# A change to a kernel

A Trainium2 kernel in raw Bass. Each change is traced through the code before it is run; then its result is given, and at the end why.

## The inputs

From the reference program:

~~~python
kernel_name = 'mk_perceiver_d2_seqx_r4_9baca3'
~~~

The reference program's inputs, by name, type and shape:

~~~text
x: float32 [1, 128, 256]
ctx_1024: float32 [1, 12544, 256]
mask_BxSxS2_bf1: bool [1, 128, 12544]
L0_xattn_Wq: float32 [256, 256]
L0_xattn_Wkv: float32 [256, 512]
L0_xattn_Wo: float32 [256, 256]
L0_attn_Wq: float32 [256, 768]
L0_attn_Wk: float32 [256, 768]
L0_attn_Wv: float32 [256, 1536]
L0_attn_Wg: float32 [256, 1536]
L0_attn_Wo: float32 [1536, 256]
L0_attn_conv_q: float32 [768, 4]
L0_attn_conv_k: float32 [768, 4]
L0_attn_conv_v: float32 [1536, 4]
L0_attn_Wgk: float32 [256, 12]
L0_attn_Wb: float32 [256, 12]
L0_attn_b_b: float32 [12]
L0_attn_A_log: float32 [12]
L0_attn_dt_bias: float32 [12]
L0_attn_g_norm_weight: float32 [128]
L0_ffn_router_w: float32 [8, 256]
L0_ffn_router_b: float32 [8]
L0_ffn_expert_w: float32 [8, 256, 256]
L0_ffn_expert_b: float32 [8, 256]
L1_xattn_Wq: float32 [256, 256]
L1_xattn_bq: float32 [256]
L1_xattn_Wk: float32 [256, 256]
L1_xattn_bk: float32 [256]
L1_xattn_Wv: float32 [256, 256]
L1_xattn_bv: float32 [256]
L1_attn_Wqkv: float32 [768, 256]
L1_attn_Wout: float32 [256, 256]
L1_attn_Wgate: float32 [256, 256]
L1_attn_bgate: float32 [256]
L1_attn_decay_param: float32 [16]
L1_ffn_Wg: float32 [256, 8]
L1_ffn_bg: float32 [8]
L1_ffn_We: float32 [8, 256, 256]
L1_ffn_be: float32 [8, 256]
~~~

## The kernel

This version passes the check below. Parts that the changes do not touch are left out, as marked.

~~~python
from contextlib import ExitStack
import concourse.bass as bass
from concourse import mybir
F32 = mybir.dt.float32
BF16 = mybir.dt.bfloat16
U8 = mybir.dt.uint8
ALU = mybir.AluOpType
ACT = mybir.ActivationFunctionType
AX = mybir.AxisListType
P = 128
D = 256
DC = D // P
# ... lines 13 to 40 left out
GH = 4
# ... lines 42 to 44 left out
E = 8
HL, DL = 16, 16
def build(nc, a, out):
# ... lines 48 to 50 left out
    def S(name):
        if name not in sems:
            sems[name] = nc.alloc_semaphore(name)
        return sems[name]
# ... lines 55 to 64 left out
    def nth(name):
        counts[name] = counts.get(name, 0) + 1
        return counts[name]
    def bc(ap, axis, shape):
        return ap.unsqueeze(axis).to_broadcast(shape)
    def wcols(w, c=DC):
        return w.rearrange("(c p) n -> p c n", c=c)
    def sb(st, name, shape, dt=F32):
        return st.enter_context(nc.sbuf_tensor(name, shape, dt))
# ... lines 74 to 79 left out
    with ctx:
        psum = ctx.enter_context(nc.psum_tensor("bank", [P, 8, 512], F32))
        bank = [psum[:, i, :] for i in range(8)]
        bankb = [b.bitcast(BF16) for b in bank]
        keep = ctx.enter_context(ExitStack())
        xres = sb(keep, "xres", [P, D])
        ident = sb(keep, "ident", [P, P])
# ... lines 87 to 93 left out
        stats = sb(keep, "stats", [P, 6])
        mv = sb(keep, "mv", [P, 2])
        rstd = sb(keep, "rstd", [P, 1])
        xn = sb(keep, "xn", [P, D])
        hT = sb(keep, "hT", [P, DC, P])
        def ln_dve(dve, tag):
            dve.bn_stats(stats[:], xres[:]).then_inc(S(tag + "_stats"), 1)
            dve.wait_ge(S(tag + "_stats"), nth(tag + "_stats"))
            dve.bn_aggr(mv[:], stats[:]).then_inc(S(tag + "_var"), 1)
            dve.wait_ge(S(tag + "_var"), nth(tag + "_var"))
            dve.wait_ge(S(tag + "_rstd"), 2)
            dve.tensor_scalar(xn[:], xres[:], mv[:, 0:1], rstd[:, 0:1], ALU.subtract, ALU.mult).then_inc(S(tag + "_xn"), 1)
            dve.wait_ge(S(tag + "_xn"), nth(tag + "_xn"))
# ... lines 107 to 117 left out
        def spin(pe, b, n):
            for _ in range(n):
                pe.matmul(bank[b][:, 0:P], ident[:], ident[:], start=True, stop=True)
# ... lines 121 to 317 left out
        with nc.Block() as block:
# ... lines 319 to 420 left out
            def _(pe):
# ... lines 422 to 510 left out
                def step(c, s, n, plan=PE0):
# ... lines 512 to 532 left out
            def _(dve):
# ... lines 534 to 570 left out
                def rescale(c, s):
                    dve.wait_ge(S("acc0"), 4 * c + 1)
                    dve.wait_ge(S("f0"), c + 1)
                    dve.tensor_tensor(acc0[:], acc0[:], bc(f0[:, s, :], 2, [P, H0, D0 + 1]), ALU.mult).then_inc(S("acc0"), 1)
                    for half in range(2):
                        dve.wait_ge(S("acc0"), 4 * c + 2 + half)
                        dve.tensor_tensor(acc0[:, :, D0], acc0[:, :, D0], den0[:, s, :, half],
                                          ALU.add).then_inc(S("acc0"), 1)
                    dve.wait_ge(S("ob0"), c + 1)
                    dve.tensor_tensor(acc0[:, :, 0:D0], acc0[:, :, 0:D0],
                                      bank[OB][:, 0:D].rearrange("p (h d) -> p h d", h=H0),
                                      ALU.add).then_inc(S("acc0"), 1)
                def penalty(c, s, n):
# ... lines 584 to 586 left out
                    dve.tensor_scalar(pen0[:], mask0[:, s], MASKED, -MASKED, ALU.mult,
                                      ALU.add).then_inc(S("pen0"), 1)
# ... lines 589 to 607 left out
                def step(c, s, n):
# ... lines 609 to 619 left out
                def last(c, s, n):
# ... lines 621 to 628 left out
            def _(act):
                first_scalar(act)
                def side(op, c, s, n):
# ... lines 632 to 639 left out
                    elif op[0] == "W":
                        act.wait_ge(S("WT1_psum"), 1)
                        act.copy(WTq[:].rearrange("p k o -> p (k o)"), bank[OB]).then_inc(S("WT1"), 1)
# ... lines 643 to 670 left out
                    elif op[0] == "F":
                        act.wait_ge(S("dm0"), c + 1)
                        act.activation(f0[:, s, :], dm0[:, s, :], ACT.Exp).then_inc(S("f0"), 1)
                def exps(c, s, half, h):
# ... lines 675 to 678 left out
                def take_exps(t):
                    act.wait_ge(S("pt0"), t + 1)
                    act.wait_ge(S("pv0"), CT * (NCH - 1))
                    act.copy(pT0[:, t].rearrange("p h q -> p (h q)"), bank[SX[t % 4]][:]).then_inc(S("pTa0"), 1)
                def read_out(c):
                    act.wait_ge(S("pv0"), CT * (c + 1))
                    act.wait_ge(S("acc0"), 4 * c + 1)
                    act.copy(ots0[:], bank[OT][:, 0:H0 // 2 * P]).then_inc(S("ots0"), 1)
                for op in ACT0[1:5] + ("W0",) + ACT0[5:]:
                    side(op, 0, 0, 0)
                def step(c, s, n):
# ... lines 690 to 697 left out
                def last(c, s, n):
# ... lines 699 to 748 left out
        def b4(i):
            return bank[i][:].rearrange("p (h t) -> p h t", h=GH)
# ... lines 751 to 755 left out
        with nc.Block() as block:
# ... lines 757 to 764 left out
            def _(pool):
# ... lines 766 to 770 left out
                def add_taps(g):
# ... lines 772 to 774 left out
                    pool.tensor_tensor(c, t[3], t[2], ALU.add).then_inc(S("tapsum"), 1)
                    pool.wait_ge(S("tapsum"), nth("tapsum"))
                    pool.tensor_tensor(c, c, t[1], ALU.add).then_inc(S("tapsum"), 1)
                    pool.wait_ge(S("tapsum"), nth("tapsum"))
                    pool.tensor_tensor(c, c, t[0], ALU.add).then_inc(S("convp"), 1)
# ... lines 780 to 786 left out
                pool.tensor_tensor(DT[:], Ec[:], bc(tri[:], 1, [P, NH, P]), ALU.mult).then_inc(S("DT"), 1)
# ... lines 788 to 792 left out
                pool.tensor_tensor(sg[:], sg[:], bc(gnw[:], 1, [P, NH, DV]), ALU.mult).then_inc(S("sgw"), 1)
# ... lines 794 to 797 left out
            def _(dve):
# ... lines 799 to 802 left out
                dve.reciprocal(rd0[:], rd0[:]).then_inc(S("o0step"), 1)
# ... lines 804 to 807 left out
                dve.tensor_tensor(o3, acc0[:, :, 0:D0], bc(rd0[:], 2, [P, H0, D0]), ALU.mult).then_inc(S("o0"), 1)
                dve.wait_ge(S("o0"), nth("o0"))
                dve.wait_ge(S("x1_psum"), 1)
                dve.tensor_tensor(xres[:], xres[:], bank[6][:, 0:D], ALU.add).then_inc(S("x1"), 1)
# ... lines 812 to 814 left out
                dve.tensor_tensor(gz[:], bank[7][:, 0:2 * NH], gbias[:], ALU.add).then_inc(S("gstep"), 1)
# ... lines 816 to 825 left out
                dve.tensor_scalar(ge[:], ge[:], 1.0, None, ALU.add).then_inc(S("ge1"), 1)
                dve.wait_ge(S("ge1"), nth("ge1"))
                dve.reciprocal(beta[:], ge[:, NH:]).then_inc(S("beta"), 1)
                dve.wait_ge(S("beta"), nth("beta"))
                dve.wait_ge(S("softplus"), 1)
                dve.tensor_tensor(gp[:], gp[:], ge[:, 0:NH], ALU.add).then_inc(S("gstep"), 1)
# ... lines 832 to 835 left out
                dve.tensor_tensor(R[:], bc(tri[:], 1, [P, NH, P]), bc(gk[:], 2, [P, NH, P]), ALU.mult).then_inc(S("R"), 1)
# ... lines 837 to 852 left out
                dve.tensor_scalar(nk[:], bank[ZB[0]][:, 0:NH], 1e-6, None, ALU.add).then_inc(S("nk"), 1)
                dve.wait_ge(S("nk"), 1)
                dve.reciprocal(ck[:], nk[:]).then_inc(S("ck"), 1)
                dve.wait_ge(S("ck"), 1)
                dve.tensor_tensor(ck[:], ck[:], beta[:], ALU.mult).then_inc(S("ck"), 1)
                for g in range(NG):
# ... lines 859 to 862 left out
                    dve.tensor_tensor(U[:, hb(g)], AT[:, hb(g)], bc(level[:, 0], 1, [P, GH, P]), ALU.mult).then_inc(S("Ustep"), 1)
                    dve.wait_ge(S("Ustep"), g + 1)
                    dve.tensor_tensor(U[:, hb(g)], U[:, hb(g)], bc(ident[:], 1, [P, GH, P]), ALU.add).then_inc(S("U1"), 1)
                    dve.wait_ge(S("U1"), g + 1)
                    dve.transpose(X[:, hb(g)], U[:, hb(g)]).then_inc(S("X1"), 1)
                def values_rows(g):
                    dve.wait_ge(S("vT"), g + 1)
                    dve.tensor_tensor(vt[:, hb(g)], b4(SIDE[g]), bc(rk[:, hb(g)], 2, [P, GH, P]), ALU.mult).then_inc(S("vt"), 1)
# ... lines 871 to 873 left out
                for n in range(1, NL + 1):
                    for g in range(NG):
# ... lines 876 to 879 left out
                        dve.tensor_tensor(Z[:, hb(g)], b4(ZB[g]), bc(level[:, n], 1, [P, GH, P]), ALU.mult).then_inc(S("Z"), 1)
                    if n == NL:
                        query_rows(2)
                    for g in range(NG):
                        dve.wait_ge(S("XZ"), NG * (n - 1) + g + 1)
                        if n < NL:
                            if n == 1:
                                dve.wait_ge(S("X1"), g + 1)
                            dve.tensor_tensor(X[:, hb(g)], X[:, hb(g)], b4(XB[g]), ALU.subtract).then_inc(S("X"), 1)
                        else:
                            dve.wait_ge(S("U"), NG * (NL - 2) + g + 1)
                            dve.tensor_tensor(U[:, hb(g)], U[:, hb(g)], b4(XB[g]), ALU.subtract).then_inc(S("U5"), 1)
                    if n == 3:
                        dve.wait_ge(S("n2q"), 1)
                        dve.tensor_scalar(tq[:], bank[SIDE[0]][:, 0:NH], 1e-6, DV * LN_EPS * DK, ALU.add, ALU.mult).then_inc(S("tq"), 1)
# ... lines 895 to 901 left out
                for g in range(NG):
                    dve.wait_ge(S("dmm"), g + 1)
                    dve.wait_ge(S("w"), g + 1)
                    dve.tensor_tensor(w[HALF:, hb(g)], w[HALF:, hb(g)], b4(ZB[g])[HALF:], ALU.subtract).then_inc(S("dl"), 1)
                dve.wait_ge(S("sgw"), 1)
                dve.wait_ge(S("tq"), 1)
                def normalised(g):
                    dve.wait_ge(S("og"), g + 1)
                    dve.wait_ge(S("rms"), g + 1)
                    dve.tensor_tensor(oh[:, hb(g)], oh[:, hb(g)], bc(ss[:, hb(g)], 2, [P, GH, DV]), ALU.mult).then_inc(S("on"), 1)
                for g in range(NG):
                    dve.wait_ge(S("osq"), g + 1)
                    dve.tensor_reduce(ss[:, hb(g)], Z[:, hb(g)], AX.X, ALU.add).then_inc(S("ss"), 1)
                    dve.wait_ge(S("ss"), 2 * g + 1)
                    dve.tensor_tensor(ss[:, hb(g)], ss[:, hb(g)], tq[:, hb(g)], ALU.add).then_inc(S("ss"), 1)
                    dve.tensor_tensor(oh[:, hb(g)], b4(XB[g]), sg[:, hb(g)], ALU.mult).then_inc(S("og"), 1)
# ... lines 918 to 921 left out
                dve.tensor_tensor(xres[:], xres[:], bank[SIDE[0]][:, 0:D], ALU.add).then_inc(S("x2"), 1)
                dve.wait_ge(S("x2"), nth("x2"))
            @block.scalar
            def _(act):
# ... lines 926 to 933 left out
                def keep_rows(g):
                    b0, n = GROUPS[g]
                    act.wait_ge(S("cproj"), g + 1)
                    act.copy(xpad[:, b0:b0 + n, TAPS - 1:], b4(GBANK[g])[:, 0:n]).then_inc(S("qcopy"), 1)
# ... lines 938 to 952 left out
                def gate(g):
                    act.wait_ge(S("gproj"), g + 1)
                    act.activation(sg[:, hb(g)], b4(SIDE[g]), ACT.Silu).then_inc(S("sg"), 1)
# ... lines 956 to 966 left out
                act.copy(oT0[:].rearrange("p k t -> p (k t)"), bank[7][:, 0:D]).then_inc(S("o0T"), 1)
# ... lines 968 to 971 left out
                act.activation(nA[:], nA[:], ACT.Exp).then_inc(S("nA"), 1)
                act.wait_ge(S("ge_in"), 1)
                act.activation(ge[:], ge[:], ACT.Exp).then_inc(S("ge"), 1)
# ... lines 975 to 986 left out
                for g in range(NG):
                    act.wait_ge(S("dsum"), g + 1)
                    act.activation(Ek[:, hb(g)], b4(DB[g]), ACT.Exp).then_inc(S("Ek"), 1)
# ... lines 990 to 1020 left out
                for g in range(NG):
                    act.wait_ge(S("wmm"), g + 1)
                    act.copy(w[:, hb(g)], b4(XB[g])).then_inc(S("w"), 1)
                for g in range(NG):
                    act.wait_ge(S("zmm"), g + 1)
                    act.copy(Z[HALF:, hb(g)], b4(ZB[g])[HALF:]).then_inc(S("z"), 1)
                for g in range(NG):
                    act.wait_ge(S("omm"), g + 1)
                    act.activation(Z[:, hb(g)], b4(XB[g]), ACT.Square).then_inc(S("osq"), 1)
                def expert(i):
                    act.wait_ge(S("e0T_psum"), i + 1)
                    act.copy(eT0[:, :, i, :], bank[EBANK[i]][:].rearrange("p (k o) -> p k o", k=DC)).then_inc(S("e0T"), 1)
                for i in range(4):
                    expert(i)
                for g in range(NG):
                    act.wait_ge(S("oT_psum"), g + 1)
                    act.copy(oT[:, hb(g)], b4(ZB[g])).then_inc(S("oT"), 1)
# ... lines 1038 to 1043 left out
            def _(pe):
# ... lines 1045 to 1051 left out
                def project(g):
                    b0, n = GROUPS[g]
                    for j in range(n):
                        b = b0 + j
                        for k in range(DC):
                            ins = pe.matmul(bank[GBANK[g]][:, j * P:(j + 1) * P], Wc[:, k, b * P:(b + 1) * P], hT[:, k, :],
                                            start=(k == 0), stop=(k == DC - 1))
                    ins.then_inc(S("cproj"), 1)
                def gate(g):
                    for k in range(DC):
                        ins = pe.matmul(bank[SIDE[g]][:], hT[:, k, :], Wg[:, k, g * 512:(g + 1) * 512],
# ... lines 1063 to 1091 left out
                spin(pe, 4, 2)
                pe.wait_ge(S("o0"), 1)
                for k in range(DC):
                    ins = pe.transpose(bank[7][:, k * P:(k + 1) * P], o0[:, k * P:(k + 1) * P], ident[:])
# ... lines 1096 to 1104 left out
                spin(pe, 3, 2)
                pe.wait_ge(S("ln1_hT"), 1)
                pe.wait_ge(S("gw_in"), 16 * GW_LOADS)
                for k in range(DC):
                    ins = pe.matmul(bank[7][:, 0:2 * NH], hT[:, k, :], Wgb[:, k, :], start=(k == 0), stop=(k == DC - 1))
# ... lines 1110 to 1122 left out
                spin(pe, 2, 5)
# ... lines 1124 to 1199 left out
                def expert(i):
                    if i in (2, 3, 7):
                        pe.wait_ge(S("e0T"), EFREED[i])
                    if EBANK[i] in XB and i < 7:
                        pe.wait_ge(S("og"), XB.index(EBANK[i]) + 1)
                    for k in range(DC):
                        for c in range(DC):
                            ins = pe.transpose(bank[EBANK[i]][:, (k * DC + c) * P:(k * DC + c + 1) * P],
                                               ew[:, i * DC + c, k * P:(k + 1) * P], ident[:])
                    ins.then_inc(S("e0T_psum"), 1)
                pe.wait_ge(S("ew0_in"), 16)
                for i in range(4):
                    expert(i)
                for g in range(NG):
                    pe.wait_ge(S("on"), g + 1)
                    heads(g, ZB[g], lambda h: oh[:, h], None, "oT_psum", True)
                    if g == 0:
                        expert(4)
                        expert(5)
                    if g:
                        into_rows(g - 1)
                into_rows(NG - 1)
                expert(6)
                expert(7)
# ... lines 1224 to 1230 stand in the diff
            rw = sb(mo, "rw" + tag, [E, D])
            rb = sb(mo, "rb" + tag, [P, E])
            eb = sb(mo, "eb" + tag, [E, D])
            order = sb(mo, "order" + tag, [P, E])
            lg = sb(mo, "lg" + tag, [P, E])
            lx = sb(mo, "lx" + tag, [P, E])
            best = sb(mo, "best" + tag, [P, 1])
            pick = sb(mo, "pick" + tag, [P, E])
            eq = sb(mo, "eq" + tag, [P, E])
            chosen = sb(mo, "chosen" + tag, [P, E])
# ... lines 1241 to 1246 stand in the diff
                if last:
                    pe.wait_ge(S(n("eT")), 2 * g + 2)
# ... lines 1249 to 1254 stand in the diff
                if router_rows:
                    sp.dma_start(rw[:], router).then_inc(S(n("rw_in")), 16)
                else:
                    sp.dma_start(rwT[:], wcols(router)).then_inc(S(n("rw_in")), 16)
                sp.dma_start(rb[:], router_bias.partition_broadcast(P)).then_inc(S(n("rb_in")), 16)
                sp.dma_start(eb[:], expert_bias).then_inc(S(n("eb_in")), 16)
                if loads:
                    loads(sp)
                if last:
                    sp.wait_ge(S(n("x")), 1)
                    sp.dma_start(out.rearrange("b q d -> (b q) d"), xres[:]).then_inc(S("out"), 16)
                    sp.wait_ge(S("out"), 16)
            def mixture_gpsimd(pool):
                for e in range(E):
                    pool.memset(order[:, e:e + 1], float(E - e)).then_inc(S(n("order")), 1)
                ln_pool(pool, n("ln"))
                if clears:
                    clears(pool)
            def mixture_tensor(pe):
                if last:
                    pe.wait_ge(S(n("eT")), 5)
                spin(pe, 3 if last else 7, 6 if last else 3)
                ln_pe(pe, n("ln"), 0)
                spin(pe, 3 if last else 7, 2)
                pe.wait_ge(S(n("rw_in")), 16)
                if router_rows:
                    for k in range(DC):
                        ins = pe.transpose(bank[1][:, k * E:(k + 1) * E], rw[:, k * P:(k + 1) * P], ident[0:E, 0:E])
                    ins.then_inc(S(n("rwT_psum")), 1)
                    pe.wait_ge(S(n("rwT")), 1)
                pe.wait_ge(S(n("ln_hT")), 1)
                if last:
                    pe.wait_ge(S(n("eT")), E)
# ... lines 1288 to 1300 stand in the diff
                    act.copy(rwT[:].rearrange("p k e -> p (k e)"), bank[1][:, 0:DC * E]).then_inc(S(n("rwT")), 1)
                ln_act(act, n("ln"), 0)
                act.wait_ge(S(n("shifted")), 1)
                act.activation(ex[:], lx[:], ACT.Exp).then_inc(S(n("ex")), 1)
# ... lines 1305 to 1314 stand in the diff
                dve.tensor_scalar(lx[:], lg[:], best[:, 0:1], None, ALU.subtract).then_inc(S(n("shifted")), 1)
                dve.wait_ge(S(n("shifted")), nth(n("shifted")))
                dve.wait_ge(S(n("order")), E)
                for r in range(top):
                    if r:
                        dve.scalar_tensor_tensor(out=lg[:], in0=pick[:], scalar=LOWEST, in1=lg[:], op0=ALU.mult,
                                                     op1=ALU.add).then_inc(S(n("step")), 1)
                        dve.wait_ge(S(n("step")), nth(n("step")))
                        dve.tensor_reduce(best[:], lg[:], AX.X, ALU.max).then_inc(S(n("step")), 1)
                        dve.wait_ge(S(n("step")), nth(n("step")))
                    dve.tensor_scalar(eq[:], lg[:], best[:, 0:1], None, ALU.is_ge).then_inc(S(n("step")), 1)
                    dve.wait_ge(S(n("step")), nth(n("step")))
                    dve.tensor_tensor(eq[:], eq[:], order[:], ALU.mult).then_inc(S(n("step")), 1)
                    dve.wait_ge(S(n("step")), nth(n("step")))
                    dve.tensor_reduce(best[:], eq[:], AX.X, ALU.max).then_inc(S(n("step")), 1)
                    dve.wait_ge(S(n("step")), nth(n("step")))
                    dve.tensor_scalar(pick[:], eq[:], best[:, 0:1], None, ALU.is_ge).then_inc(S(n("step")), 1)
                    dve.wait_ge(S(n("step")), nth(n("step")))
                    if r:
                        dve.tensor_tensor(chosen[:], chosen[:], pick[:], ALU.add).then_inc(S(n("step")), 1)
                        dve.wait_ge(S(n("step")), nth(n("step")))
                    else:
                        dve.tensor_copy(chosen[:], pick[:]).then_inc(S(n("step")), 1)
                        dve.wait_ge(S(n("step")), nth(n("step")))
                dve.wait_ge(S(n("ex")), 1)
                dve.tensor_tensor(wt[:], ex[:], chosen[:], ALU.mult).then_inc(S(n("step")), 1)
                dve.wait_ge(S(n("step")), nth(n("step")))
                dve.tensor_reduce(total[:], ex[:] if top == 1 else wt[:], AX.X, ALU.add).then_inc(S(n("step")), 1)
                dve.wait_ge(S(n("step")), nth(n("step")))
# ... lines 1344 to 1358 stand in the diff
        QAT = DC * 10 * P
        OAT = QAT + H1 * P
        lT = home[:, 0:QAT].rearrange("p (k b o) -> p k b o", k=DC, b=10)
        qrows = home[0:KONES, QAT:OAT].bitcast(BF16).rearrange("r (s h q) -> r s h q", s=2, h=H1)
        ots1 = home[:, OAT:OAT + GH * P]
        o1 = home[:, OAT + GH * P:OAT + GH * P + D]
        blk16 = home[:, OAT + GH * P + D:OAT + GH * P + D + P]
        qf = home[:, OAT + GH * P + D + P:OAT + GH * P + 2 * D + P].rearrange("p (b q) -> p b q", b=DC)
        q3 = home[:, OAT + GH * P + 2 * D + P:OAT + GH * P + 2 * D + P + 3 * DC * P // 2].bitcast(BF16).rearrange(
            "p (t b q) -> p t b q", t=3, b=DC)
        dec = sb(lw, "dec", [P, DC])
        bg = sb(lw, "bg", [P, DC])
        xb = ExitStack()
        acc1 = sb(xb, "acc1", [P, H1, D1 + 1])
# ... lines 1373 to 1391 left out
        def gather(sp, c, half):
            for part in range(GPARTS):
                heads = slice(part * H1 // GPARTS, (part + 1) * H1 // GPARTS)
# ... lines 1395 to 1401 left out
        def l1_loads(sp):
# ... lines 1403 to 1406 left out
            for c in range(DC):
                sp.dma_start(dec[:, c:c + 1], dp[c].unsqueeze(1).to_broadcast([HL // DC, DL]).unsqueeze(2)
# ... lines 1409 to 1433 left out
        moe0 = experts("moe0", a["L0_ffn_router_w"], True, a["L0_ffn_router_b"], a["L0_ffn_expert_b"], 1, False,
# ... lines 1435 to 1469 left out
        def second_sync(sp):
# ... lines 1471 to 1475 left out
            def late_weights(sp, part):
                if part == 0:
# ... lines 1478 to 1514 left out
        def second_gpsimd(pool):
            def maximum(c):
# ... lines 1517 to 1523 left out
                pool.tensor_tensor(neg1[:], neg1[:], n31[:, 0, 0:H1], ALU.subtract).then_inc(S("maxstep1"), 1)
# ... lines 1525 to 1527 left out
                pool.tensor_tensor(n31[:, 2, 0:H1], neg1[:], n31[:, 1, 0:H1], ALU.subtract).then_inc(S("n31"), 1)
                if some(c - 1):
                    pool.wait_ge(S("f1"), c - 1)
                pool.tensor_tensor(dm1[:, s], run1[:, 1 - s], run1[:, s], ALU.subtract).then_inc(S("dm1"), 1)
            def rescale(c):
                pool.wait_ge(S("acc1"), 2 * c + 1)
                pool.wait_ge(S("f1"), c + 1)
                pool.tensor_tensor(acc1[:], acc1[:], bc(f1[:, c % 2, :], 2, [P, H1, D1 + 1]), ALU.mult).then_inc(S("acc1"), 1)
            def block_mask():
                pool.memset(blk16[:], 1.0).then_inc(S("blk16"), 1)
                pool.wait_ge(S("blk16"), nth("blk16"))
                v = blk16[:].rearrange("p (b u) -> p b u", u=DL)
                pool.affine_select(out=v, in_=v, compare_op=ALU.is_ge, fill=0.0, base=0,
                                              pattern=[[-DL, P // DL], [0, DL]], channel_multiplier=1).then_inc(S("blk16"), 1)
                pool.wait_ge(S("blk16"), nth("blk16"))
                pool.affine_select(out=v, in_=v, compare_op=ALU.is_ge, fill=0.0, base=DL - 1,
                                              pattern=[[DL, P // DL], [0, DL]], channel_multiplier=-1).then_inc(S("blk16"), 1)
# ... lines 1545 to 1561 left out
        def second_tensor(pe):
# ... lines 1563 to 1659 left out
            def pick_rows(i):
                pe.wait_ge(S("lT"), (0, 0, 1, 2)[i])
# ... lines 1662 to 1670 left out
            pe.wait_ge(S("lT"), len(LB))
            for n, op in enumerate(PRO1):
# ... lines 1673 to 1682 left out
                elif n > len(PRO1) - 5:
                    spin(pe, 6, 2)
# ... lines 1685 to 1702 left out
        def second_vector(dve):
            def query():
                dve.wait_ge(S("q1_psum"), 1)
                for b in range(DC):
                    dve.tensor_scalar(qf[:, b], bank[5][:, b * P:(b + 1) * P], b1[:, 0, b:b + 1], S1,
                                                ALU.add, ALU.mult).then_inc(S("qf"), 1)
# ... lines 1709 to 1711 left out
                dve.tensor_tensor(qf[:], qf[:], q3[:, 0], ALU.subtract).then_inc(S("qf"), 1)
# ... lines 1713 to 1715 left out
                dve.tensor_tensor(q3[:, 2], qf[:], q3[:, 1], ALU.subtract).then_inc(S("q3"), 1)
# ... lines 1717 to 1734 left out
            def add_values(c):
                dve.wait_ge(S("acc1"), 2 * c + 2)
                dve.wait_ge(S("ob1"), c + 1)
                dve.tensor_tensor(acc1[:], acc1[:],
                                  bank[sm_bank(("R", c, 0))].rearrange("p (h d) -> p h d", h=H1)[:, :, 0:D1 + 1],
                                  ALU.add).then_inc(S("acc1"), 1)
# ... lines 1741 to 1747 left out
            ln_dve(dve, "ln2")
            dve.wait_ge(S("bv1_in"), 16)
            dve.tensor_tensor(xres[:], xres[:], bv1[:], ALU.add).then_inc(S("x3"), 1)
# ... lines 1751 to 1763 left out
        def second_scalar(act):
            def rows_of_maximum(c):
                act.wait_ge(S("mt1"), c + 1)
                act.copy(n3T1[:, c % 2, :], bankb[sm_bank(("M", c, 0))][0:3 * HP, 0:P]).then_inc(S("n3T1"), 1)
                act.wait_ge(S("dm1"), c + 1)
                act.activation(f1[:, c % 2, :], dm1[:, c % 2, :], ACT.Exp).then_inc(S("f1"), 1)
            def softmax(c, u):
# ... lines 1771 to 1774 left out
                act.activation(p1[:, g % PR, :], bank[ST1[g % 3]][:], ACT.Exp).then_inc(S("exp1"), 1)
            ln_act(act, "ln2", 4)
            for i, b in enumerate(LB):
                act.wait_ge(S("lT_psum"), i + 1)
                act.copy(lT[:, :, 2 * i:2 * i + 2, :], bank[b][:].rearrange("p (k c o) -> p k c o", k=DC, c=2)
                         ).then_inc(S("lT"), 1)
            for i in range(NPICK):
                act.wait_ge(S("qpick_psum"), i + 1)
                act.copy(qrows[0:KROWS, 0].rearrange("r (b l) q -> r l b q", b=DC)[:, 2 * i:2 * i + 2],
                         bank[PBANK[i]][0:KROWS].rearrange("r (l b q) -> r l b q", l=2, b=DC)).then_inc(S("qpicked"), 1)
            def take_late(i):
# ... lines 1786 to 1788 left out
                act.copy(v1late[:, i, 0:H1 * (D1 + 1)].rearrange("p (h d) -> p h d", h=H1)[:, :, 0:D1],
# ... lines 1790 to 1793 left out
            act.activation(dec[:], dec[:], ACT.Exp, scale=-1.0).then_inc(S("edec"), 1)
# ... lines 1795 to 1803 left out
                            for u in (4 * t + 2 * k + 4, 4 * t + 2 * k + 5):
                                if u < UNITS:
                                    softmax(c, u)
                                elif c + 1 < NCH:
                                    softmax(c + 1, u - UNITS)
                        for kind, d, h in plan1(c, t, k):
                            if kind == "M":
                                rows_of_maximum(d)
        moe0[0].close()
        l1.close()
        la = ExitStack()
        eT1 = sb(la, "eT1", [P, DC, E, D])
        qkv = sb(la, "qkv", [P, 6, P])
        ng = sb(la, "ng", [P, 4, P])
# ... lines 1818 to 1830 stand in the diff
            dve.wait_ge(S("lstep"), nth("lstep"))
            o3 = o1[:].rearrange("p (h d) -> p h d", h=H1)
            dve.tensor_tensor(o3, acc1[:, :, 0:D1], bc(rd1[:], 2, [P, H1, D1]), ALU.mult).then_inc(S("lstep"), 1)
            dve.wait_ge(S("lstep"), nth("lstep"))
            dve.tensor_tensor(xres[:], xres[:], o1[:], ALU.add).then_inc(S("lstep"), 1)
            dve.wait_ge(S("lstep"), nth("lstep"))
            ln_dve(dve, "ln3")
            dve.wait_ge(S("edec"), 1)
            dve.tensor_scalar(dec[:], dec[:], 1.0, None, ALU.add).then_inc(S("decstep"), 1)
            dve.wait_ge(S("decstep"), nth("decstep"))
            dve.reciprocal(dec[:], dec[:]).then_inc(S("decstep"), 1)
# ... lines 1842 to 1893 stand in the diff
            act.wait_ge(S("gate_psum"), 1)
            for c in range(DC):
                act.activation(gl[:, c], bank[6][:, c * P:(c + 1) * P], ACT.Sigmoid,
                               bias=bg[:, c:c + 1]).then_inc(S("gate"), 1)
# ... lines 1898 to 1903 stand in the diff
                for k in range(DC):
                    for c in range(DC):
# ... lines 1906 to 1947 stand in the diff
                moe0[1](sp)
                second_sync(sp)
                sp.wait_ge(S("ln3_xn"), 1)
                moe1[1](sp)
            @block.gpsimd
            def _(pool):
                moe0[2](pool)
                second_gpsimd(pool)
                linear_gpsimd(pool)
                moe1[2](pool)
            @block.tensor
            def _(pe):
                moe0[3](pe)
                second_tensor(pe)
                linear_tensor(pe)
                moe1[3](pe)
            @block.scalar
            def _(act):
# ... lines 1966 to 1968 left out
                moe1[4](act)
            @block.vector
            def _(dve):
# ... lines 1972 to 1974 left out
                moe1[5](dve)
        moe1[0].close()
        la.close()
# ... lines 1978 to 1996 left out
~~~

## The check

Each version is built for the chip and then run in the instruction-level simulator with its race detector on. The run must end, and the outputs must be finite and agree with the reference within bounds. A version can fail by a data race, a semaphore race, a deadlock, NaN or inf, wrong values, a read of memory that it has not written, or a refusal by the build. The simulator fills memory that was never written with NaN and refuses most reads of bytes that still belong to an earlier tile. The race detector takes semaphore waits and drains, with what follows from them, as order. Queue order serves between TensorE's matmuls and transposes, except in the row-tile case below; on another engine it does not order a compute instruction's write after an earlier compute instruction's read, whatever the distance. It also counts as data races, when nothing orders them, two engines on one PSUM bank and 32-partition quadrant, reads included; two matmuls from different row tiles of one tiling mode into one bank and quadrant; and two Pool instructions in which different Q7 cores both read or both write the same 16 partitions, the cores being counted from each operand's start partition. A wait on an engine's compute instruction covers its earlier compute instructions. Most reads of SBUF or PSUM bytes last written under another tensor's name are refused, padding included.

## Change 1, to the kernel above

~~~diff
--- before.py
+++ after.py
@@ -1224,7 +1224,7 @@
         gd.close()
         xa.close()
         gw.close()
-        def experts(tag, router, router_rows, router_bias, expert_bias, top, last, loads=None, clears=None, turned=None):
+        def experts(tag, router, router_rows, router_bias, expert_bias, top, last, loads=None, clears=None, turned=None, x=xres):
             mo = ExitStack()
             eT = turned
             rwT = sb(mo, "rwT" + tag, [P, DC, E])
@@ -1241,6 +1241,7 @@
             ex = sb(mo, "ex" + tag, [P, E])
             total = sb(mo, "total" + tag, [P, 1])
             wt = sb(mo, "wt" + tag, [P, E])
+            wr = sb(mo, "wr" + tag, [P, E])
             wtT = rw[:, 0:P]
             n = lambda name: tag + name
             def product(pe, g):
@@ -1249,6 +1250,11 @@
                 b = (5, 6, 7, 0)[g]
                 for k in range(DC):
                     ins = pe.matmul(bank[b][:], hT[:, k, :], eT[:, k, 2 * g:2 * g + 2].rearrange("p e o -> p (e o)"),
+                                    start=(k == 0), stop=(k == DC - 1))
+                ins.then_inc(S(n("y")), 1)
+            def single_product(pe, e):
+                for k in range(DC):
+                    ins = pe.matmul(bank[0][:, e % 2 * D:(e % 2 + 1) * D], hT[:, k, :], eT[:, k, e, :],
                                     start=(k == 0), stop=(k == DC - 1))
                 ins.then_inc(S(n("y")), 1)
             def mixture_sync(sp):
@@ -1288,13 +1294,15 @@
                 for k in range(DC):
                     ins = pe.matmul(bank[2][:, 0:E], hT[:, k, :], rwT[:, k, :], start=(k == 0), stop=(k == DC - 1))
                 ins.then_inc(S(n("logits_psum")), 1)
-                for g in range(E // 2):
+                for g in range(E // 2 - 1):
                     product(pe, g)
                 pe.wait_ge(S(n("wt")), 1)
                 pe.transpose(bank[1][0:E, 0:P], wt[:], ident[:]).then_inc(S(n("wtT_psum")), 1)
+                single_product(pe, E - 2)
                 pe.wait_ge(S(n("wtT")), 1)
                 pe.wait_ge(S(n("eb_in")), 16)
                 pe.matmul(bank[2][:, 0:D], wtT[:], eb[:], start=True, stop=True).then_inc(S(n("bias_psum")), 1)
+                single_product(pe, E - 1)
             def mixture_scalar(act):
                 if router_rows:
                     act.wait_ge(S(n("rwT_psum")), 1)
@@ -1305,10 +1313,18 @@
                 act.wait_ge(S(n("wtT_psum")), 1)
                 act.copy(wtT[:], bank[1][0:E, 0:P]).then_inc(S(n("wtT")), 1)
             def mixture_vector(dve):
-                ln_dve(dve, n("ln"))
+                dve.bn_stats(stats[:], x[:]).then_inc(S(n("ln_stats")), 1)
+                dve.wait_ge(S(n("ln_stats")), 1)
+                dve.bn_aggr(mv[:], stats[:]).then_inc(S(n("ln_var")), 1)
+                dve.wait_ge(S(n("ln_var")), 1)
+                dve.tensor_scalar(xn[:], x[:], mv[:, 0:1], None, ALU.subtract).then_inc(S(n("ln_xn")), 1)
+                if x is not xres:
+                    dve.tensor_copy(xres[:], x[:]).then_inc(S(n("x_copy")), 1)
                 dve.wait_ge(S(n("rb_in")), 16)
+                dve.wait_ge(S(n("ln_rstd")), 2)
                 dve.wait_ge(S(n("logits_psum")), 1)
-                dve.tensor_tensor(lg[:], bank[2][:, 0:E], rb[:], ALU.add).then_inc(S(n("step")), 1)
+                dve.scalar_tensor_tensor(out=lg[:], in0=bank[2][:, 0:E], scalar=rstd[:, 0:1], in1=rb[:], op0=ALU.mult,
+                                         op1=ALU.add).then_inc(S(n("step")), 1)
                 dve.wait_ge(S(n("step")), nth(n("step")))
                 dve.tensor_reduce(best[:], lg[:], AX.X, ALU.max).then_inc(S(n("step")), 1)
                 dve.wait_ge(S(n("step")), nth(n("step")))
@@ -1344,15 +1360,23 @@
                 dve.reciprocal(total[:], total[:]).then_inc(S(n("step")), 1)
                 dve.wait_ge(S(n("step")), nth(n("step")))
                 dve.tensor_scalar(wt[:], wt[:], total[:, 0:1], None, ALU.mult).then_inc(S(n("wt")), 1)
-                dve.wait_ge(S(n("wt")), nth(n("wt")))
+                dve.wait_ge(S(n("wt")), 1)
+                dve.tensor_scalar(wr[:], wt[:], rstd[:, 0:1], None, ALU.mult).then_inc(S(n("wr")), 1)
+                dve.wait_ge(S(n("wr")), 1)
+                if x is not xres:
+                    dve.wait_ge(S(n("x_copy")), 1)
                 for e in range(E):
-                    dve.wait_ge(S(n("y")), e // 2 + 1)
+                    if e == E - 1:
+                        dve.wait_ge(S(n("bias_psum")), 1)
+                        dve.tensor_tensor(xres[:], xres[:], bank[2][:, 0:D], ALU.add).then_inc(S(n("step")), 1)
+                        dve.wait_ge(S(n("step")), nth(n("step")))
+                    dve.wait_ge(S(n("y")), e // 2 + 1 + e // (E - 1))
                     dve.scalar_tensor_tensor(out=xres[:], in0=bank[(5, 6, 7, 0)[e // 2]][:, (e % 2) * D:(e % 2 + 1) * D],
-                                                 scalar=wt[:, e:e + 1], in1=xres[:], op0=ALU.mult, op1=ALU.add).then_inc(S(n("step")), 1)
-                    dve.wait_ge(S(n("step")), nth(n("step")))
-                dve.wait_ge(S(n("bias_psum")), 1)
-                dve.tensor_tensor(xres[:], xres[:], bank[2][:, 0:D], ALU.add).then_inc(S(n("x")), 1)
-                dve.wait_ge(S(n("x")), nth(n("x")))
+                                                 scalar=wr[:, e:e + 1], in1=xres[:], op0=ALU.mult, op1=ALU.add
+                                                 ).then_inc(S(n("step" if e < E - 1 else "x")), 1)
+                    if e < E - 1:
+                        dve.wait_ge(S(n("step")), nth(n("step")))
+                dve.wait_ge(S(n("x")), 1)
             return mo, mixture_sync, mixture_gpsimd, mixture_tensor, mixture_scalar, mixture_vector
         lw = ExitStack()
         lraw = sb(lw, "lraw", [P, 10, D])
@@ -1818,13 +1842,16 @@
         kvp = sb(la, "kvp", [P, DC, P])
         scan = sb(la, "scan", [P, 4, P])
         qs = sb(la, "qs", [P, DC, P])
-        rden = sb(la, "rden", [P, DC, P])
+        den = sb(la, "den", [P, HL])
+        rden = sb(la, "rden", [P, D])
         ol = sb(la, "ol", [P, DC, P])
         gl = sb(la, "gl", [P, DC, P])
         spare = sb(la, "spare", [P, 1])
         EB = (0, 1, 2, 7)
         def linear_gpsimd(pool):
             ln_pool(pool, "ln3")
+        def two_blocks(i):
+            return bank[i][:, 0:D].rearrange("p (c t) -> p c t", c=DC)
         def linear_vector(dve):
             dve.wait_ge(S("acc1"), 2 * NCH + 1)
             dve.reciprocal(rd1[:], acc1[:, :, D1]).then_inc(S("lstep"), 1)
@@ -1842,52 +1869,60 @@
             dve.wait_ge(S("decstep"), nth("decstep"))
             dve.tensor_scalar(dec[:], dec[:], 1e-8, None, ALU.max).then_inc(S("dec"), 1)
             dve.wait_ge(S("dec"), 1)
-            q4 = qkv[:, 0:4]
+            q, k, v = (qkv[:, DC * i:DC * i + DC] for i in range(3))
+            eq, ek = ng[:, 0:DC], ng[:, DC:2 * DC]
             dve.wait_ge(S("qkv_psum"), 1)
-            dve.tensor_scalar(ng[:], b4(3), 0.0, None, ALU.min).then_inc(S("ng"), 1)
-            dve.wait_ge(S("eng"), 1)
-            dve.scalar_tensor_tensor(out=q4, in0=b4(3), scalar=0.0, in1=ng[:], op0=ALU.max,
-                                     op1=ALU.add).then_inc(S("phi"), 1)
-            dve.wait_ge(S("phi"), 1)
+            dve.tensor_scalar(gl[:], two_blocks(3), 0.0, None, ALU.max).then_inc(S("pos"), 1)
+            dve.wait_ge(S("pos"), nth("pos"))
+            dve.wait_ge(S("exps"), 1)
+            dve.scalar_tensor_tensor(out=k, in0=ek, scalar=1.0, in1=gl[:], op0=ALU.min, op1=ALU.add).then_inc(S("phi"), 1)
+            dve.wait_ge(S("phi"), nth("phi"))
             for c in range(DC):
                 d = dec[:, c:c + 1].to_broadcast([P, P])
-                dve.tensor_tensor_scan(scan[:, 2 + c], d, qkv[:, 2 + c], 0.0, ALU.mult, ALU.add).then_inc(S("lstep"), 1)
-                dve.wait_ge(S("lstep"), nth("lstep"))
-                dve.tensor_tensor(qs[:, c], qkv[:, c], scan[:, 2 + c], ALU.mult).then_inc(S("qs"), 1)
+                dve.tensor_tensor_scan(scan[:, 2 + c], d, k[:, c], 0.0, ALU.mult, ALU.add).then_inc(S("kscan"), 1)
+            dve.wait_ge(S("qkv_psum"), 2)
+            dve.tensor_scalar(ol[:], two_blocks(4), 0.0, None, ALU.max).then_inc(S("pos"), 1)
+            dve.wait_ge(S("pos"), nth("pos"))
+            dve.wait_ge(S("exps"), 2)
+            dve.scalar_tensor_tensor(out=q, in0=eq, scalar=1.0, in1=ol[:], op0=ALU.min, op1=ALU.add).then_inc(S("phi"), 1)
+            dve.wait_ge(S("phi"), nth("phi"))
+            dve.wait_ge(S("kscan"), DC)
+            dve.tensor_tensor(qs[:], q, scan[:, 2:4], ALU.mult).then_inc(S("qs"), 1)
             dve.wait_ge(S("vl"), 1)
-            dve.tensor_tensor(kvp[:], qkv[:, 2:4], qkv[:, 4:6], ALU.mult).then_inc(S("lstep"), 1)
+            dve.tensor_tensor(kvp[:], k, v, ALU.mult).then_inc(S("lstep"), 1)
             dve.wait_ge(S("lstep"), nth("lstep"))
+            dve.wait_ge(S("den_psum"), 1)
+            dve.tensor_scalar(den[:], bank[5][:, D:D + HL], 1e-6, None, ALU.max).then_inc(S("lstep"), 1)
+            dve.wait_ge(S("lstep"), nth("lstep"))
+            dve.reciprocal(den[:], den[:]).then_inc(S("rden"), 1)
             for c in range(DC):
                 d = dec[:, c:c + 1].to_broadcast([P, P])
-                dve.tensor_tensor_scan(scan[:, c], d, kvp[:, c], 0.0, ALU.mult, ALU.add).then_inc(S("lstep"), 1)
-                dve.wait_ge(S("lstep"), nth("lstep"))
-            dve.tensor_tensor(ol[:], qkv[:, 0:2], scan[:, 0:2], ALU.mult).then_inc(S("lstep"), 1)
-            dve.wait_ge(S("den_psum"), 1)
-            dve.tensor_scalar(rden[:], bank[5][:, 0:D].rearrange("p (c t) -> p c t", c=DC), 1e-6, None, ALU.max).then_inc(S("lstep"), 1)
-            dve.wait_ge(S("lstep"), nth("lstep") + 1)
-            dve.reciprocal(rden[:], rden[:]).then_inc(S("rden"), 1)
-            dve.wait_ge(S("rden"), nth("rden"))
-            dve.tensor_tensor(ol[:], ol[:], rden[:], ALU.mult).then_inc(S("ol"), 1)
-            dve.wait_ge(S("ol"), nth("ol"))
-            dve.tensor_tensor(kvp[:], ol[:], qkv[:, 4:6], ALU.subtract).then_inc(S("mixstep"), 1)
+                dve.tensor_tensor_scan(scan[:, c], d, kvp[:, c], 0.0, ALU.mult, ALU.add).then_inc(S("vscan"), 1)
+            dve.wait_ge(S("vscan"), DC)
+            dve.tensor_tensor(ol[:], q, scan[:, 0:2], ALU.mult).then_inc(S("lstep"), 1)
+            dve.wait_ge(S("lstep"), nth("lstep"))
+            dve.wait_ge(S("rden_psum"), 1)
+            dve.tensor_tensor(ol[:], ol[:], two_blocks(3), ALU.mult).then_inc(S("ol"), 1)
+            dve.wait_ge(S("ol"), 1)
+            dve.tensor_tensor(kvp[:], ol[:], v, ALU.subtract).then_inc(S("mixstep"), 1)
             dve.wait_ge(S("mixstep"), nth("mixstep"))
             dve.wait_ge(S("gate"), DC)
-            dve.tensor_tensor(kvp[:], kvp[:], gl[:], ALU.mult).then_inc(S("mixstep"), 1)
-            dve.wait_ge(S("mixstep"), nth("mixstep"))
-            dve.tensor_tensor(kvp[:], kvp[:], qkv[:, 4:6], ALU.add).then_inc(S("mixed"), 1)
+            dve.tensor_tensor(kvp[:], kvp[:], gl[:], ALU.mult).then_inc(S("mixed"), 1)
             dve.wait_ge(S("x5_psum"), 1)
-            dve.tensor_tensor(xres[:], xres[:], bank[5][:, 0:D], ALU.add).then_inc(S("x5"), 1)
-            dve.wait_ge(S("x5"), nth("x5"))
         def linear_scalar(act):
             def expert(i):
                 act.wait_ge(S("moe1eT_psum"), i + 1)
                 act.copy(eT1[:, :, i, :], bank[EB[i % 4]][:].rearrange("p (k o) -> p k o", k=DC)).then_inc(S("moe1eT"), 1)
             ln_act(act, "ln3", 0)
-            act.wait_ge(S("ng"), 1)
-            act.activation(ng[:], ng[:], ACT.Exp).then_inc(S("eng"), 1)
+            act.wait_ge(S("qkv_psum"), 1)
+            act.activation(ng[:, DC:2 * DC], two_blocks(3), ACT.Exp).then_inc(S("exps"), 1)
             act.wait_ge(S("qkv_psum"), 2)
-            act.copy(qkv[:, 4:6], bank[4][:, 0:D].rearrange("p (c t) -> p c t", c=2)).then_inc(S("vl"), 1)
+            act.activation(ng[:, 0:DC], two_blocks(4), ACT.Exp).then_inc(S("exps"), 1)
+            act.wait_ge(S("qkv_psum"), 3)
+            act.copy(qkv[:, 2 * DC:3 * DC], two_blocks(5)).then_inc(S("vl"), 1)
             expert(0)
+            act.wait_ge(S("rden"), 1)
+            act.copy(rden[:].rearrange("p (h d) -> p h d", h=HL), bc(den[:], 2, [P, HL, DL])).then_inc(S("rden_wide"), 1)
             expert(1)
             act.activation(spare[:], bg[:, 0:1], ACT.Sigmoid)
             expert(2)
@@ -1898,6 +1933,8 @@
             for i in range(3, E):
                 expert(i)
         def linear_tensor(pe):
+            def wout(k):
+                return lT[:, k, 6:8, :].rearrange("p c o -> p (c o)")
             def expert(i):
                 if i >= 4:
                     pe.wait_ge(S("moe1eT"), i - 3)
@@ -1906,42 +1943,51 @@
                         ins = pe.transpose(bank[EB[i % 4]][:, (k * DC + c) * P:(k * DC + c + 1) * P],
                                            ew[:, i * DC + c, k * P:(k + 1) * P], ident[:])
                 ins.then_inc(S("moe1eT_psum"), 1)
-            spin(pe, 6, 9)
+            spin(pe, 6, 17)
             ln_pe(pe, "ln3", 0)
             spin(pe, 6, 2)
             pe.wait_ge(S("ln3_hT"), 1)
-            for b in range(6):
-                o = bank[3][:, b * P:(b + 1) * P] if b < 4 else bank[4][:, (b - 4) * P:(b - 3) * P]
-                for k in range(DC):
-                    ins = pe.matmul(o, lT[:, k, b, :], hT[:, k, :], start=(k == 0), stop=(k == DC - 1))
-                if b in (3, 5):
-                    ins.then_inc(S("qkv_psum"), 1)
+            for i, part in ((3, 1), (4, 0), (5, 2)):
+                for c in range(DC):
+                    for k in range(DC):
+                        ins = pe.matmul(bank[i][:, c * P:(c + 1) * P], lT[:, k, DC * part + c, :], hT[:, k, :],
+                                        start=(k == 0), stop=(k == DC - 1))
+                ins.then_inc(S("qkv_psum"), 1)
             pe.wait_ge(S("moe1ew_in"), 16)
             expert(0)
             expert(1)
-            spin(pe, 6, 7)
-            pe.wait_ge(S("qs"), DC)
-            pe.matmul(bank[5][:, 0:D], blk16[:], qs[:].rearrange("p c t -> p (c t)"), start=True,
-                      stop=True).then_inc(S("den_psum"), 1)
+            spin(pe, 6, 5)
+            pe.wait_ge(S("qs"), 1)
+            for c in range(DC):
+                ins = pe.matmul(bank[5][:, D + c * (HL // DC):D + (c + 1) * (HL // DC)], qs[:, c, :],
+                                blk16[:].rearrange("p (h d) -> p h d", d=DL)[:, :, 0], start=True, stop=True)
+            ins.then_inc(S("den_psum"), 1)
+            pe.wait_ge(S("vl"), 1)
+            pe.matmul(bank[4][:, 0:D], ident[:], xres[:], start=True, stop=False)
+            for k in range(DC):
+                pe.matmul(bank[4][:, 0:D], qkv[:, 2 * DC + k, :], wout(k), start=False, stop=False)
+            pe.wait_ge(S("rden_wide"), 1)
+            for c in range(DC):
+                ins = pe.transpose(bank[3][:, c * P:(c + 1) * P], rden[:, c * P:(c + 1) * P], ident[:])
+            ins.then_inc(S("rden_psum"), 1)
             expert(2)
-            expert(3)
-            spin(pe, 6, 10)
+            spin(pe, 6, 3)
             pe.wait_ge(S("ol"), 1)
             for b in range(DC):
                 for k in range(DC):
                     ins = pe.matmul(bank[6][:, b * P:(b + 1) * P], lT[:, k, 8 + b, :], ol[:, k, :],
                                     start=(k == 0), stop=(k == DC - 1))
             ins.then_inc(S("gate_psum"), 1)
+            expert(3)
             expert(4)
-            expert(5)
             pe.wait_ge(S("mixed"), 1)
             for k in range(DC):
-                ins = pe.matmul(bank[5][:, 0:D], kvp[:, k, :], lT[:, k, 6:8, :].rearrange("p c o -> p (c o)"),
-                                start=(k == 0), stop=(k == DC - 1))
+                ins = pe.matmul(bank[4][:, 0:D], kvp[:, k, :], wout(k), start=False, stop=(k == DC - 1))
             ins.then_inc(S("x5_psum"), 1)
+            expert(5)
             expert(6)
             expert(7)
-        moe1 = experts("moe1", a["L1_ffn_Wg"], False, a["L1_ffn_bg"], a["L1_ffn_be"], 2, True, turned=eT1)
+        moe1 = experts("moe1", a["L1_ffn_Wg"], False, a["L1_ffn_bg"], a["L1_ffn_be"], 2, True, turned=eT1, x=bank[4][:, 0:D])
         with nc.Block() as block:
             @block.sync
             def _(sp):
~~~

### Trace

1. The hunks in order.
- `experts` gains `x=xres`.
- New SBUF `wr` [P, 8].
- New `single_product(pe, e)` on bank 0, columns 0:256 or 256:512, incrementing `y`.
- Tensor mixture: three `product` calls, then `single_product(6)` after the `wt` transpose and `single_product(7)` after the bias matmul.
- Vector mixture: layer norm inlined without `rstd`, logits scaled by `rstd`, optional copy of `x` to `xres`, `wr = wt*rstd`, bias added before e=7, new `y` counts.
- Linear layer: `den` [P, 16], `rden` as [P, D], `two_blocks`.
- `linear_vector`: separate k and q paths, semaphores `pos`, `exps`, `kscan`, `vscan`, `rden`, `rden_psum`.
- `linear_scalar`: Exp straight from banks 3 and 4, `vl` from bank 5, widening of `den`.
- `linear_tensor`: k in bank 3, q in bank 4, v in bank 5, den in bank 5 columns 256:272, residual accumulated in bank 4, transposes into bank 3.
- `moe1` gets `x=bank[4][:, 0:D]`.

2. Norm algebra. `xn = x - mean` makes hT lack the factor `rstd`. Logits become `bank[2]*rstd + rb`, and each expert term is scaled by `wr[:, e]`. The factor is per token, which is the partition of both results, so the values agree. `rstd` is read after `dve.wait_ge(S(n("ln_rstd")), 2)`, and `wt` and `wr` are each waited on before their readers. This closes.

3. Expert counts. PE increments `y` once per product: 1, 2, 3 for pairs 0 to 2, then 4 for e=6 and 5 for e=7. DVE waits `e // 2 + 1 + e // (E - 1)`: e=0 gives 1, e=3 gives 2, e=6 gives 3+1+0=4, e=7 gives 3+1+1=5. The counts match the data, and there is no deadlock, because PE's wait on `wtT` depends only on `wt`, which DVE produces before its expert loop.

4. Bank 0 during those last two experts. Question: is DVE's read for e=6 kept apart from PE's write for e=7? DVE does
`dve.wait_ge(S(n("y")), 4)` and then reads `bank[(5, 6, 7, 0)[3]][:, 0:256]`, bank 0, all four quadrants. PE runs `single_product(pe, E - 2)`, waits `wtT` and `eb_in`, issues the bias matmul and then `single_product(pe, E - 1)`, writing bank 0 columns 256:512.
Neither wait before it concerns DVE's expert loop: `wtT` comes from ScalarE after the `wt` transpose, `eb_in` from a DMA. In the other direction, DVE's e=6 instruction has only seen y=4; the wait for `bias_psum` and for y=5 come under e=7. Thus no semaphore orders the read before the write or after it. The columns are disjoint, yet the Trainium skill's PSUM page places the collision at bank × quadrant, disjoint columns included. The old code wrote both halves in one `product` before DVE's wait for y=4, so it had no such overlap. This is a bank conflict, present in `moe0` already and again in `moe1`.

5. Linear layer, k and q. `max(x,0) + min(exp(x),1)` equals the old elu form plus one. DVE waits pos=1, exps=1, phi=1 before the k scans, then qkv_psum=2, pos=2, exps=2, phi=2, kscan=2 before `qs`. `gl` and `ol` are temporaries: both reads are finished at the `phi` waits, and ScalarE rewrites `gl` only after `gate_psum`, which follows `ol`. Both close. Banks 3 and 4 may be read by both ScalarE and DVE only if ordered, so check: for bank 3, DVE's `two_blocks(3)` max and ScalarE's Exp both wait only on qkv_psum=1. DVE writes pos=1 and ScalarE does not wait on it; DVE waits exps only after its read. These are two engines reading one bank with no order, which the check counts, reads included. The same pair occurs on bank 4 with qkv_psum=2. The old code had ScalarE work on `ng` in SBUF after DVE's `ng` increment, so this is new.

6. Bank 5. Question: is the den matmul after ScalarE's read of v? ScalarE's `act.copy(qkv[:, 2 * DC:3 * DC], two_blocks(5))` increments `vl`. PE waits `qs` at 1, writes bank 5 columns 256:272, and only afterwards waits `vl`. `qs` follows exps=2, which precedes the copy on ScalarE's queue and so does not cover it. `expert(0)` and `expert(1)` wait on nothing from ScalarE, since i < 4. A third unordered bank pair.

7. Remaining PE order. The bank 4 residual group starts after `vl` and `qs`, which cover both readers of bank 4. It opens with start=True on `ident` times `xres`, and the later matmuls have start=False; no other group opens in bank 4, so the partial sum holds. The value is x + v·W + (gate·(o−v))·W, the same mixture. Transposes into bank 3 wait `rden_wide`, which follows `den_psum` and hence `qs`, covering earlier readers.

8. Progress. PE gives den_psum, DVE gives `rden`, ScalarE widens after `expert(0)`, PE gives `rden_psum`, DVE then reaches `ol`. ScalarE's `expert(1)` and `expert(2)` need PE work that comes no later than this chain requires. `expert(4)` to `expert(7)` wait moe1eT 1 to 4, all reachable. No cycle.

9. `lstep` now has one increment per `nth` wait, so the vanished `+ 1` leaves no gap. The strided moving operand `blk16[...][:, :, 0]` is [P, 8] and the output [P, 8]; 128 columns of `qs` give 128 output partitions. Legal. `den`, `wr` and `rden` are written before their reads. In `moe1`, `xres` is copied from bank 4 after `x5_psum`, and `x_copy` is waited on before the first accumulation.

10. Weighing. Values, counts and progress hold up. Four bank pairs have no ordering: bank 0 in both mixtures, banks 3 and 4 between DVE and ScalarE, bank 5 between ScalarE and PE. The one in `moe0` on bank 0 is earliest in the program, and its lack of order is independent of timing. The forecast is a report from the race detector for a PSUM bank conflict.

Verdict before the run: it fails with a data race (chance of passing: 4 in 100).

### Result

The version failed with a data race.

~~~text
PsumBankConflict: PSUM bank conflict (core 0): DVE READ(bank) and the earlier PE WRITE(bank) both use PSUM bank 0, partitions 0-31, and nothing orders them: the earlier instruction is PE instruction #1412 and engine DVE is only synchronized with PE instructions through #1409.
Prior Instruction I-5196 :  PE Matmult out=[dt.float32@bank_set+256:[[4096, 128], [1, 256]]] in=[dt.float32@home_set+3840:[[6144, 128], [1, 256]], dt.float32@hT_set+128:[[256, 128], [1, 128]]] start_tensor_calc=False stop_tensor_calc=True tile_size=(128, 128) tile_position=(0, 0)  update:S[moe0y]++1
Current Instruction I-11622 : DVE TensorScalarPtr wait:S[moe0y]>=4 out=[dt.float32@xres_set:[[256, 128], [1, 256]]] in=[dt.float32@bank_set:[[4096, 128], [1, 256]], dt.float32@wrmoe0_set+6:[[8, 128], [1, 1]], dt.float32@xres_set:[[256, 128], [1, 256]]] op0=AluOpType.mult reverse0=False op1=AluOpType.add reverse1=False apply_transpose=False is_tensor_scalar_addr=False is_scalar_tensor_tensor=True is_tensor_tensor_scan=False negate_second_output=False  update:S[moe0step]++1
~~~

## Trying a fix

Step 4: DVE I-11622 waits `moe0y` at 4, covering PE #1409, while #1412, `single_product(7)`, writes bank 0. Waiting for 5 orders both mixtures. Steps 5 and 6 name the unordered pairs on banks 3, 4 and 5; Exp needs `pos`, and the den matmuls need `vl`.

~~~diff
--- before.py
+++ after.py
@@ -1371,5 +1371,5 @@
                         dve.tensor_tensor(xres[:], xres[:], bank[2][:, 0:D], ALU.add).then_inc(S(n("step")), 1)
                         dve.wait_ge(S(n("step")), nth(n("step")))
-                    dve.wait_ge(S(n("y")), e // 2 + 1 + e // (E - 1))
+                    dve.wait_ge(S(n("y")), e // 2 + 1 + e // (E - 2))
                     dve.scalar_tensor_tensor(out=xres[:], in0=bank[(5, 6, 7, 0)[e // 2]][:, (e % 2) * D:(e % 2 + 1) * D],
                                                  scalar=wr[:, e:e + 1], in1=xres[:], op0=ALU.mult, op1=ALU.add
@@ -1916,6 +1916,8 @@
             ln_act(act, "ln3", 0)
             act.wait_ge(S("qkv_psum"), 1)
+            act.wait_ge(S("pos"), 1)
             act.activation(ng[:, DC:2 * DC], two_blocks(3), ACT.Exp).then_inc(S("exps"), 1)
             act.wait_ge(S("qkv_psum"), 2)
+            act.wait_ge(S("pos"), 2)
             act.activation(ng[:, 0:DC], two_blocks(4), ACT.Exp).then_inc(S("exps"), 1)
             act.wait_ge(S("qkv_psum"), 3)
@@ -1959,9 +1961,9 @@
             spin(pe, 6, 5)
             pe.wait_ge(S("qs"), 1)
+            pe.wait_ge(S("vl"), 1)
             for c in range(DC):
                 ins = pe.matmul(bank[5][:, D + c * (HL // DC):D + (c + 1) * (HL // DC)], qs[:, c, :],
                                 blk16[:].rearrange("p (h d) -> p h d", d=DL)[:, :, 0], start=True, stop=True)
             ins.then_inc(S("den_psum"), 1)
-            pe.wait_ge(S("vl"), 1)
             pe.matmul(bank[4][:, 0:D], ident[:], xres[:], start=True, stop=False)
             for k in range(DC):
~~~

PE reaches `y` = 5 without DVE's expert loop, so e=6 can wait for it. `pos` 1 and 2 come before DVE's waits on `exps` 1 and 2, and `vl` needs nothing from the den matmuls, so no cycle arises. The remaining risk is a bank reuse in left-out `second_tensor`, or another pair hidden behind the first report; the printed orders otherwise close. Chance of passing: 82 in 100.

The patched version passed the check.

The run confirms that the patched version passes in the simulator; it was not run on a chip. The patch cures the fault: the read of bank 0 for e=6 now follows both halves. It gives up the overlap of that read with `single_product(pe, E - 1)`, and ScalarE's two Exps now follow DVE's reads. As the hunks were tried together, the waits on `pos` and the moved `vl` wait are not proven needed by any run.

## Why change 1 failed

The deciding rule, in both the check and the Trainium skill's PSUM page, is that two engines on one bank and 32-partition quadrant need an order, even at disjoint columns. Before the change, `product(pe, 3)` filled both halves of bank 0 before its increment, so DVE's wait for 4 covered them. On a chip the accesses of the failing version are equally unordered; if they overlap, the page gives `PSUM_COLLISION` and wrong read data. Whether they would overlap in time is not run.

The trace in hindsight. The forecast was right. Step 4 decided it: "no semaphore orders the read before the write or after it", with the very bank and pair that the message names. Step 3's recount holds for the failing version: waits of 4 for e=6 and 5 for e=7.

Steps 5 and 6 named further unordered pairs, on banks 3 and 4 (DVE against ScalarE) and on bank 5 (ScalarE against PE). The run stopped earlier, so no report of them was seen. The patched version orders them all: the Exps wait for `pos` at 1 and 2, and the wait for `vl` stands before the den matmuls. Its pass supports steps 2 and 7 to 9 only as far as the simulator goes.

To carry over. When one matmul product is split into halves with separate semaphore counts, check whether a reader released by the first count can meet the second half's write in the same PSUM bank and quadrant. Disjoint columns do not separate them.
